# A change to a kernel

A Trainium2 kernel in raw Bass. Each change is traced through the code before it is run; then its result is given, and at the end why.

## The inputs

From the reference program:

~~~python
kernel_name = 'mk_decoder_preln_d1_seqx_r8_d7a0a1'
~~~

The reference program's inputs, by name, type and shape:

~~~text
x: float32 [8, 128, 512]
ctx_4096: float32 [8, 128, 512]
mask_BxSxS2_bk0: bool [8, 128, 128]
L0_attn_A_log: float32 [512, 16]
L0_attn_D: float32 [512]
L0_attn_x_proj_w: float32 [48, 512]
L0_attn_dt_proj_w: float32 [512, 16]
L0_attn_dt_proj_b: float32 [512]
L0_xattn_position_bias: float32 [32, 128, 128]
L0_xattn_ln_weight: float32 [512]
L0_xattn_w_q: float32 [4096, 512]
L0_xattn_w_k: float32 [4096, 512]
L0_xattn_w_v: float32 [4096, 512]
L0_xattn_w_out: float32 [512, 4096]
L0_ffn_W: float32 [512, 512]
L0_ffn_b: float32 [512]
L0_ffn_A: float32 [16, 16, 512]
L0_ffn_B: float32 [16, 512, 16]
L0_ffn_probs: float32 [16]
~~~

## The kernel

This version passes the check below. Parts that the changes do not touch are left out, as marked.

~~~python
from contextlib import ExitStack
import concourse.bass as bass
from concourse import mybir
F32 = mybir.dt.float32
F32R = mybir.dt.float32r
BF16 = mybir.dt.bfloat16
U8 = mybir.dt.uint8
ALU = mybir.AluOpType
ACT = mybir.ActivationFunctionType
AX_X = mybir.AxisListType.X
P = 128
B = 8
S = 128
D = 512
C = D // P
T = B * S
H = 32
N = 16
R = 16
RX = R + 2 * N
G = 4
NG = H // G
HB = B // 2
HT = HB * S
KP = 2 * G
STEPS = 2 * H
TRI = 3
NSTEP = N * C
E = 16
ER = E * 16 // P
WARM = 24
KY = 6
KZ = 10
SUMS = 2 * G + B
SPAN = 16
LEAD = 4
PER = 10
EPS = 1e-5
MASKED = -1e30
def decoder_layer(nc, a):
    k_dram = nc.dram_tensor("k_scratch", (STEPS, P, HT), F32, kind="Internal").ap()
    v_dram = nc.dram_tensor("v_scratch", (STEPS, P, HT), F32, kind="Internal").ap()
    xp_dram = nc.dram_tensor("xp_scratch", (2, N, T), F32, kind="Internal").ap()
    v_dram_g = v_dram.rearrange("(q h) p x -> q p h x", h=G)
    with ExitStack() as whole:
        def sb(stack, name, shape, dt=F32, side="left"):
            return stack.enter_context(nc.sbuf_tensor(name, shape, dt, side=side))
        acc = whole.enter_context(nc.psum_tensor("acc", [P, 4, 512], F32))
        misc = whole.enter_context(nc.psum_tensor("misc", [P, 4, 512], F32))
        psQ, psS, psT, psO = (misc[:, i, :] for i in range(4))
        b_ps = [bank.rearrange("p a t -> p (a t)") for bank in (acc[:, 2:4, :], misc[:, 0:2, :])]
        h_ps = misc[:, 2:4, :].rearrange("p a t -> p (a t)")
        base = sb(whole, "base", [P, B, D])
        ident = sb(whole, "ident", [P, P])
        maskadd = sb(whole, "maskadd", [P, B, S], BF16)
        anykey = sb(whole, "anykey", [P, B])
        lnw = sb(whole, "lnw", [P, C])
        stats = sb(whole, "stats", [P, B, 6])
        mv = sb(whole, "mv", [P, B, 2])
        var = sb(whole, "var", [P, 2 * B])
        rstd = sb(whole, "rstd", [P, 2 * B])
        tmp8 = sb(whole, "tmp8", [P, 2 * B])
        with ExitStack() as low:
            ctx_hi = sb(low, "ctx_hi", [P, C, T], F32R, "right")
            ctx_lo = sb(low, "ctx_lo", [P, C, T], F32R, "right")
            wraw = sb(low, "wraw", [P, C, G * P], F32, "right")
            wk_hi = sb(low, "wk_hi", [P, C, G * P], F32R, "right")
            wk_lo = sb(low, "wk_lo", [P, C, G * P], F32R, "right")
            wv_hi = sb(low, "wv_hi", [P, C, G * P], F32R, "right")
            wv_lo = sb(low, "wv_lo", [P, C, G * P], F32R, "right")
            kst = [sb(low, f"kst{i}", [P, HT], F32, "right") for i in range(2)]
# ... lines 72 to 109 left out
        pt_sb = [sb(whole, f"pt_sb{i}", [P, HB, S]) for i in pair]
        bias = [sb(whole, f"bias{i}", [P, S]) for i in pair]
        bm = [sb(whole, f"bm{i}", [P, HB, S]) for i in pair]
        negm = [sb(whole, f"negm{i}", [P, HB]) for i in pair]
# ... lines 114 to 120 left out
        def sem(name):
            return whole.enter_context(nc.semaphore(name))
# ... lines 123 to 133 left out
        ffn_in, out_stored = sem("ffn_in"), sem("out_stored")
        ident_set, ident_done, mask_done = sem("ident_set"), sem("ident_done"), sem("mask_done")
        ctx_hi_done, ctx_lo_done = sem("ctx_hi_done"), sem("ctx_lo_done")
        wk_hi_0, wk_lo_0 = sem("wk_hi_0"), sem("wk_lo_0")
        w_hi_done, w_lo_done = sem("w_hi_done"), sem("w_lo_done")
        k_done, k_evac, v_done, v_evac = sem("k_done"), sem("k_evac"), sem("v_done"), sem("v_evac")
        ln_var, ln_log, ln_exp = sem("ln_var"), sem("ln_log"), sem("ln_exp")
        ln1_done = sem("ln1_done")
# ... lines 142 to 151 left out
        wo_hi_done, wo_lo_done = sem("wo_hi_done"), sem("wo_lo_done")
        q_done, q_evac, s_done, sb_done = sem("q_done"), sem("q_evac"), sem("s_done"), sem("sb_done")
        bm_done = sem("bm_done")
        mx_done, exp_done, rec_done, recv_done = sem("mx_done"), sem("exp_done"), sem("rec_done"), sem("recv_done")
        p_ready, t_done, pt_evac, pv_done = sem("p_ready"), sem("t_done"), sem("pt_evac"), sem("pv_done")
        ot_hi_done, ot_lo_done, o_done, x2_done = sem("ot_hi_done"), sem("ot_lo_done"), sem("o_done"), sem("x2_done")
        eb_done, weff_ps, weff_sum = sem("eb_done"), sem("weff_ps"), sem("weff_sum")
        weff_hi_done, weff_lo_done = sem("weff_hi_done"), sem("weff_lo_done")
        ln3_done, bias_added, zf_ps = sem("ln3_done"), sem("bias_added"), sem("zf_ps")
        zf_hi_done, zf_lo_done, f_done, out_ready = sem("zf_hi_done"), sem("zf_lo_done"), sem("f_done"), sem("out_ready")
        dve_chain = sem("dve_chain")
        block = whole.enter_context(nc.Block())
        def pipeline(eng, step, behind=lambda g: None):
            for g in range(4):
                step(g, g, 0)
                behind(g)
            with eng.Fori(2, H // 2 - 1) as i:
                for p in pair:
                    step(2 * i + p, p, 0)
            for g in range(H - 2, H + 4):
                step(g, g, g // H)
            with eng.Fori(H // 2 + 2, H - 1) as i:
                for p in pair:
                    step(2 * i + p, p, 1)
            for g in range(STEPS - 2, STEPS + 3):
                step(g, g, 1)
        def known(g):
            return isinstance(g, int)
        def runs(g):
            return not known(g) or 0 <= g < STEPS
        def in_count(g, p, n):
            return n * (g // 2 + 1) if known(g) else n // 2 * (g - p) + n
        @block.sync
        def _(sp):
            for c in range(C):
                sp.dma_start(wraw[:, c], a["wk"][0][:, c]).then_inc(ctx_in[c], 16)
                sp.dma_start(ctx_raw[:, c], a["ctxT"][:, c]).then_inc(ctx_in[c], 16)
            for i in range(2):
                sp.dma_start(w_tok[:, HB * i:HB * (i + 1)],
                             a["x"][HB * i:HB * (i + 1)].rearrange("b t d -> t b d")).then_inc(x_in[i], 16)
            for dst, src in ((negA, "A_log"), (dskip, "D"), (dtb, "dt_b"), (xpw, "xp_w"), (dtw, "dt_w"), (lnw, "ln_w")):
                sp.dma_start(dst[:], a[src]).then_inc(params_in, 16)
            sp.dma_start(maskraw[:], a["mask"].rearrange("b q k -> q b k")).then_inc(params_in, 16)
            def k_store(g, j):
                sp.wait_ge(k_evac, KP * g + j + 1)
                sp.dma_start(k_dram[H * (j % 2) + G * g + j // 2], kst[j % 2][:]).then_inc(k_stored[j % 2], 16)
            def v_store(g, q):
                sp.wait_ge(v_evac, B * g + 2 * q + 2)
                sp.dma_start(v_dram_g[NG * (q // 2) + g, :, :, 2 * P * (q % 2):2 * P * (q % 2 + 1)],
                             vst[q % 2][:, :, :, :].rearrange("p h b d -> p h (b d)")).then_inc(v_stored[q % 2], 16)
            def load_w(w_of_group, c):
                sp.dma_start(wraw[:, c], w_of_group[:, c]).then_inc(wraw_in, 16)
            def k_group(g, more, start=3):
                for j in range(KP):
                    k_store(g, j)
                    if more and start <= j < start + C:
                        if j == start:
                            sp.wait_ge(w_lo_done, 2 * g + 1)
                        load_w(a["wk"][g + 1], j - start)
            def v_group(g, more):
                for q in range(4):
                    v_store(g, q)
                    if more and 1 <= q < 3:
                        if q == 1:
                            sp.wait_ge(w_lo_done, 2 * g + 2)
                        for c in range(2 * (q - 1), 2 * q):
                            load_w(a["wv"][g + 1], c)
            for c in range(C):
                sp.wait_ge(wk_lo_0, c + 1)
                load_w(a["wv"][0], c)
            k_group(0, True, KP - C)
            v_group(0, True)
            sp.wait_ge(dt_ps, C)
            sp.wait_ge(xp_stored, 16)
            sp.dma_start(base[:], a["x"].rearrange("b t d -> t b d")).then_inc(x_again, 16)
            with sp.Fori(1, NG - 1) as g:
                k_group(g, True)
                v_group(g, True)
            def load_wq(h, p):
                sp.dma_start(wq_raw[p][:], a["wq"][h]).then_inc(wq_in[p], 16)
            def load_kb(g, h, p):
                sp.dma_start(k_sb[p][:], k_dram[g]).then_inc(kb_in[p], 16)
                sp.dma_start(bias[p][:], a["pbias"][h]).then_inc(kb_in[p], 16)
            for j in range(KY):
                k_store(NG - 1, j)
            sp.wait_ge(y_ready, NSTEP)
            for g in range(2):
                load_wq(g, g)
            for j in range(KY, KP):
                k_store(NG - 1, j)
            v_store(NG - 1, 0)
            for i in range(2):
                sp.wait_ge(k_stored[i], 16 * KP // 2 * NG)
            sp.wait_ge(v_stored[1], 16 * 2 * (NG - 1))
            sp.wait_ge(v_stored[0], 16 * 2 * (NG - 1) + 16)
            sp.wait_ge(yt_ps, B)
            load_kb(0, 0, 0)
            def head(g, half):
                return g % H if known(g) else g - H * half
# ... lines 251 to 285 left out
                sp.wait_ge(out_ready, b + 1)
                sp.dma_start(a["out"][b], base[:, b]).then_inc(out_stored, 16)
            sp.wait_ge(out_stored, 16 * B)
        @block.tensor
        def _(pe):
            def three(out, w_hi, w_lo, m_hi, m_lo, first, last):
                pe.matmul(out, w_hi, m_hi, start=first, stop=False)
                pe.matmul(out, w_hi, m_lo, start=False, stop=False)
                return pe.matmul(out, w_lo, m_hi, start=False, stop=last)
            def k_part(j, bank, c):
                hd, half = slice(j // 2 * P, (j // 2 + 1) * P), slice(j % 2 * HT, (j % 2 + 1) * HT)
                return three(acc[:, bank], wk_hi[:, c, hd], wk_lo[:, c, hd], ctx_hi[:, c, half], ctx_lo[:, c, half],
                             c == 0, c == C - 1)
            def k_sum(g, j):
                if j < 2:
                    pe.wait_ge(v_evac, B * g + j - 1)
                else:
                    pe.wait_ge(k_evac, KP * g + j - 1)
                for c in range(C):
                    mm = k_part(j, j % 2, c)
                mm.then_inc(k_done, 1)
            def v_sum(g, b):
                if b < 2:
                    pe.wait_ge(k_evac, KP * g + KP - 1 + b)
                else:
                    pe.wait_ge(v_evac, B * g + b - 1)
                tok = slice(b * S, (b + 1) * S)
                for c in range(C):
                    mm = three(acc[:, b % 2], ctx_hi[:, c, tok], ctx_lo[:, c, tok], wv_hi[:, c], wv_lo[:, c],
                               c == 0, c == C - 1)
                mm.then_inc(v_done, 1)
            pe.wait_ge(ident_done, 1)
            for i in range(WARM):
                pe.transpose(misc[:, i % 4, 0:P], ident[:], ident[:])
            for c in range(C):
                pe.wait_ge(ctx_hi_done, c + 1)
                for j in range(4):
                    w_part, m_part = slice(j // 2 * P, (j // 2 + 1) * P), slice(j % 2 * HT, (j % 2 + 1) * HT)
                    pe.matmul(acc[:, j], wk_hi[:, c, w_part], ctx_hi[:, c, m_part], start=(c == 0), stop=False)
                pe.wait_ge(ctx_lo_done, c + 1)
                pe.wait_ge(wk_lo_0, c + 1)
                for j in range(4):
                    w_part, m_part = slice(j // 2 * P, (j // 2 + 1) * P), slice(j % 2 * HT, (j % 2 + 1) * HT)
                    pe.matmul(acc[:, j], wk_hi[:, c, w_part], ctx_lo[:, c, m_part], start=False, stop=False)
                    mm = pe.matmul(acc[:, j], wk_lo[:, c, w_part], ctx_hi[:, c, m_part], start=False, stop=(c == C - 1))
                    if c == C - 1:
                        mm.then_inc(k_done, 1)
            def k_sum_0(j):
                pe.wait_ge(k_evac, j - 3 if j < 6 else j - 1)
                for c in range(C):
                    mm = k_part(j, j % 2, c)
                mm.then_inc(k_done, 1)
            def dt_proj(c):
                if c >= 2:
                    pe.wait_ge(sp_abs, c - 1)
                for half in range(2):
                    mm = pe.matmul(misc[:, 2 * (c % 2) + half], dtw[:, c * P:(c + 1) * P],
                                   xp_sb[0:R, half * HT:(half + 1) * HT], start=True, stop=True)
                mm.then_inc(dt_ps, 1)
            def x_chunk(c):
                if c >= 2:
                    pe.wait_ge(xt_evac, c)
                for b in range(B):
                    if c == 0:
                        pe.wait_ge(ln1_done, b + 1)
                    mm = pe.transpose(misc[:, 2 * min(c, 1) + b // HB, b % HB * S:(b % HB + 1) * S],
                                      w_tok[:, b, c * P:(c + 1) * P], ident[:])
                mm.then_inc(xt_ps, 1)
            def x_proj(c):
                pe.wait_ge(xt_evac, c + 1)
                for half in range(2):
                    mm = pe.matmul(misc[0:RX, half], xpw[:, c], y[:, c, half * HT:(half + 1) * HT],
                                   start=(c == 0), stop=(c == C - 1))
                if c == C - 1:
                    mm.then_inc(xp_ps, 1)
            k_sum_0(4)
            k_sum_0(5)
            x_chunk(0)
            x_chunk(1)
            k_sum_0(6)
            x_chunk(2)
            pe.wait_ge(params_in, 16 * 7)
            x_proj(0)
            x_proj(1)
            x_chunk(3)
            x_proj(2)
            x_proj(3)
            k_sum_0(7)
            pe.wait_ge(w_lo_done, 1)
            v_sum(0, 0)
            pe.wait_ge(xp_evac, 1)
            for c in range(2):
                dt_proj(c)
            v_sum(0, 1)
            for c in range(2, C):
                dt_proj(c)
            for b in range(2, B):
                v_sum(0, b)
            def k_group(g, js):
                pe.wait_ge(w_lo_done, 2 * g)
                for j in js:
                    k_sum(g, j)
            def v_group(g, bs=range(B)):
                pe.wait_ge(w_lo_done, 2 * g + 1)
                for b in bs:
                    v_sum(g, b)
            with pe.Fori(1, NG - 1) as g:
                k_group(g, range(KP))
                v_group(g)
            def last_sums(js):
                for j in js:
                    if j in (0, KP):
                        pe.wait_ge(w_lo_done, 2 * (NG - 1) + j // KP)
                    if j < KP:
                        k_sum(NG - 1, j)
                    else:
                        v_sum(NG - 1, j - KP)
            last_sums(range(KY))
            pe.wait_ge(y_ready, NSTEP)
            for b in range(B):
                if b >= 4:
                    pe.wait_ge(x1_done, b - 3)
                for c in range(C):
                    mm = pe.transpose(misc[:, b % 4, c * P:(c + 1) * P], y[:, c, b * S:(b + 1) * S], ident[:])
                mm.then_inc(yt_ps, 1)
            last_sums(range(KY, KZ))
            for c in range(C):
                if c >= 2:
                    pe.wait_ge(z_lo_done, c - 1)
                for b in range(B):
                    if c == 0:
                        pe.wait_ge(zn_done, b + 1)
                    mm = pe.transpose(misc[:, 2 * (c % 2) + b // HB, b % HB * S:(b % HB + 1) * S],
                                      w_tok[:, b, c * P:(c + 1) * P], ident[:])
                mm.then_inc(zt_ps, 1)
                last_sums([KZ + c])
            pe.wait_ge(z_lo_done, C)
            def weff_sum_of(c):
                if c == 0:
                    pe.wait_ge(eb_done, ER)
                    pe.wait_ge(q_evac, STEPS)
                else:
                    pe.wait_ge(weff_sum, c)
                for e in range(ER):
                    mm = pe.matmul(psQ, ea_sb[:, e, c * P:(c + 1) * P], eb_sb[:, e], start=(e == 0), stop=(e == ER - 1))
                mm.then_inc(weff_ps, 1)
            def f_input(half, *free):
                bank = acc if half else misc
                for c in range(C):
                    pe.wait_ge(*free[c])
                    for b in range(HB):
                        if c == 0:
                            pe.wait_ge(ln3_done, half * HB + b + 1)
                        mm = pe.transpose(bank[:, c, b * S:(b + 1) * S], xn[:, half * HB + b, c * P:(c + 1) * P], ident[:])
                    mm.then_inc(zf_ps, 1)
            def step(g, par, half):
# ... lines 442 to 446 left out
                if runs(g):
                    tok = slice(half * HT, (half + 1) * HT)
                    pe.wait_ge(wq_lo_done, g + 1)
                    if not known(g) or g:
# ... lines 451 to 455 left out
                if runs(g - 2):
# ... lines 457 to 459 left out
                    for b in range(HB):
                        mm = pe.transpose(psT[:, b * S:(b + 1) * S], prob[p][:, b], ident[:])
                    mm.then_inc(t_done, 1)
                if runs(g - 1):
# ... lines 464 to 467 left out
                    for b in range(HB):
                        mm = pe.matmul(psS[:, b * S:(b + 1) * S], q_sb[1 - p][:, b * S:(b + 1) * S],
                                       k_sb[1 - p][:, b * S:(b + 1) * S], start=True, stop=True)
                    mm.then_inc(s_done, 1)
                if known(g) and STEPS <= g <= STEPS + 1:
                    weff_sum_of(2 * (g - STEPS) + 1)
                if runs(g - 3):
                    h = (g - 3) % H if known(g) else 1
                    q = 1 - p
                    if known(g) and g == 3:
                        pe.wait_ge(k_evac, KP * NG)
                        pe.wait_ge(v_evac, B * NG)
                    pe.wait_ge(ot_lo_done, g - 2)
                    pe.wait_ge(wo_lo_done, g - 2)
                    for b in range(HB):
                        tok = slice(b * S, (b + 1) * S)
                        if known(g) and g - 3 == H:
                            pe.wait_ge(x2_done, b + 1)
# ... lines 486 to 488 left out
                if runs(g - 2):
# ... lines 490 to 493 left out
                    for b in range(HB):
                        mm = pe.matmul(psO[:, b * S:(b + 1) * S], v_sb[p][:, b], pt_sb[p][:, b], start=True, stop=True)
                    mm.then_inc(pv_done, 1)
            def behind(g):
                if g == 1:
                    last_sums(range(KZ + C, SUMS))
            pipeline(pe, step, behind)
            for half in range(2):
                if half:
                    f_input(1, *((x2_done, HB + c + 1) for c in range(C)))
                for b in range(half * HB, (half + 1) * HB):
                    if half:
                        pe.wait_ge(out_ready, b - HB + 1)
                    tok = slice(b * S, (b + 1) * S)
                    for c in range(C):
                        if b == half * HB:
# ... lines 510 to 516 left out
        def _(act):
            def inverse_root(n, part):
                act.wait_ge(ln_var, n)
                act.activation(tmp8[:, part], var[:, part], ACT.Ln).then_inc(ln_log, 1)
                act.wait_ge(ln_log, n)
                act.activation(rstd[:, part], tmp8[:, part], ACT.Exp, scale=-0.5).then_inc(ln_exp, 1)
            def split_w(m, hi):
                act.wait_ge(wraw_in, 16 * C * m)
                act.activation(hi[:], wraw[:], ACT.Copy).then_inc(w_hi_done, 1)
            def k_copy(g, j, first=False):
                act.wait_ge(k_done, KP * g + j + 1)
                if not first or j >= 2:
                    act.wait_ge(k_stored[j % 2], 16 * (KP // 2 * g + j // 2))
                bank = j if first and j < 4 else j % 2
                act.activation(kst[j % 2][:], acc[:, bank], ACT.Copy).then_inc(k_evac, 1)
            def v_copy(g, b, first=False):
                act.wait_ge(v_done, B * g + b + 1)
                q = b // 2
                if not first or q >= 2:
                    act.wait_ge(v_stored[q % 2], 16 * (2 * g + q // 2))
                act.activation(vst[q % 2][:, :, b % 2], acc[:, b % 2].rearrange("p (h d) -> p h d", d=P),
                               ACT.Copy).then_inc(v_evac, 1)
            def dA_exp(n, c):
                act.wait_ge(da_free, C * n + c + 1)
                act.activation(dA[c % 2][:, :, 1:S], dt_[:, c].rearrange("p (b s) -> p b s", s=S)[:, :, 1:S],
                               ACT.Exp, scale=negA[:, c, n:n + 1]).then_inc(da_ready, 1)
            def load_bc(n):
                if n >= TRI:
                    act.wait_ge(prod_done, C * (n - TRI + 1))
                    act.wait_ge(b_ready, n - TRI + 1)
                elif n == 2:
                    act.wait_ge(sp_done, C)
                act.dma_start(bc[n % TRI][:], xp_dram[:, n].partition_broadcast(P)).then_inc(bc_in[n % TRI], 16)
            def b_copy(n):
                act.wait_ge(bc_in[n % TRI], 16 * (n // TRI + 1))
                if n >= 2:
                    act.wait_ge(dbx_done, C * (n - 1))
                act.activation(b_ps[n % 2], bc[n % TRI][:, 0], ACT.Copy).then_inc(b_ready, 1)
            def exps(done, upto):
                for j in range(done, upto):
                    n, c = j // C, j % C
                    dA_exp(n, c)
                    if c == 2 and n + 2 < N:
                        load_bc(n + 2)
                    if c == 3 and n + 1 < N:
                        b_copy(n + 1)
                return max(done, upto)
            def due(s):
                return min(NSTEP, max(0, LEAD + PER * s // SPAN))
            for c in range(C):
                act.wait_ge(ctx_in[c], 32)
                act.activation(wk_hi[:, c], wraw[:, c], ACT.Copy).then_inc(wk_hi_0, 1)
                act.activation(ctx_hi[:, c], ctx_raw[:, c], ACT.Copy).then_inc(ctx_hi_done, 1)
            act.wait_ge(ident_done, 1)
            act.activation(anykey[:, 0:1], ident[:, 0:1], ACT.Ln, bias=1.0)
            for j in range(2):
                k_copy(0, j, True)
            inverse_root(1, slice(0, B))
            for j in range(2, 5):
                k_copy(0, j, True)
            split_w(1, wv_hi)
            k_copy(0, 5, True)
            def x_copy(c):
                act.wait_ge(xt_ps, c + 1)
                act.activation(y[:, c].rearrange("p (h t) -> p h t", t=HT), misc[:, 2 * min(c, 1):2 * min(c, 1) + 2],
                               ACT.Copy).then_inc(xt_evac, 1)
            x_copy(0)
            x_copy(1)
            k_copy(0, 6, True)
            x_copy(2)
            x_copy(3)
            act.wait_ge(params_in, 16 * 7)
            act.activation(negA[:], negA[:], ACT.Exp).then_inc(a_exp, 1)
            act.wait_ge(a_exp, 1)
            act.activation(negA[:], negA[:], ACT.Copy, scale=-1.0).then_inc(a_neg, 1)
            act.wait_ge(xp_ps, 1)
            act.activation(xp_sb[0:RX, :].rearrange("p (h t) -> p h t", t=HT), misc[0:RX, 0:2], ACT.Copy).then_inc(xp_evac, 1)
            act.wait_ge(xp_evac, 1)
            act.dma_start(xp_dram.rearrange("a n t -> (a n) t"), xp_sb[R:RX, :]).then_inc(xp_stored, 16)
            k_copy(0, 7, True)
            split_w(2, wk_hi)
            v_copy(0, 0, True)
            def softplus_exp(c):
                act.wait_ge(sp_max, c + 1)
                act.activation(w[:, c].rearrange("p (h t) -> p h t", t=HT), misc[:, 2 * (c % 2):2 * (c % 2) + 2], ACT.Abs,
                               bias=dtb[:, c:c + 1]).then_inc(sp_abs, 1)
                act.wait_ge(sp_abs, c + 1)
                act.activation(w[:, c], w[:, c], ACT.Exp, scale=-1.0).then_inc(sp_exp, 1)
            def softplus_log(c):
                act.wait_ge(sp_exp, c + 1)
                act.activation(u[:, c], w[:, c], ACT.Ln, bias=1.0).then_inc(sp_log, 1)
            for n in range(2):
                act.wait_ge(xp_stored, 16)
                load_bc(n)
            softplus_exp(0)
            softplus_exp(1)
            v_copy(0, 1, True)
            softplus_exp(2)
            softplus_exp(3)
            softplus_log(0)
            v_copy(0, 2, True)
            softplus_log(1)
            softplus_log(2)
            softplus_log(3)
            v_copy(0, 3, True)
            b_copy(0)
            act.wait_ge(a_neg, 1)
            emitted = exps(0, 2)
            for c in range(C):
                act.wait_ge(u_done, c + 1)
                act.activation(y[:, c], y[:, c], ACT.Copy, scale=dskip[:, c:c + 1]).then_inc(y0_done, 1)
            for b in range(4, B):
                emitted = exps(emitted, due(b - B))
                v_copy(0, b, True)
            for g in range(1, NG):
                for i in range(SUMS if g < NG - 1 else KZ - 2):
                    if i == 1:
                        act.wait_ge(v_done, B * g)
                        split_w(2 * g + 1, wv_hi)
                    if i == KP and g < NG - 1:
                        act.wait_ge(k_done, KP * g + KP)
                        split_w(2 * g + 2, wk_hi)
                    emitted = exps(emitted, due(SPAN * (g - 1) + i))
                    if i < KP:
                        k_copy(g, i)
                    else:
                        v_copy(g, i - KP)
            def last_copies(js):
                for j in js:
                    if j < KP:
                        k_copy(NG - 1, j)
                    else:
                        v_copy(NG - 1, j - KP)
            inverse_root(2, slice(0, 2 * B))
            last_copies(range(KZ - 2, KZ))
            def split_wq(g, p):
                act.wait_ge(wq_in[p], in_count(g, p, 16))
                if not known(g) or g > 1:
                    act.wait_ge(q_done, g - 1)
                act.activation(wq_hi[p][:], wq_raw[p][:], ACT.Copy).then_inc(wq_hi_done, 1)
            def split_wo(g, p):
                act.wait_ge(wo_in[p], in_count(g, p, 16))
                if not known(g) or g > 1:
                    act.wait_ge(o_done, g - 1)
                act.activation(wo_hi[p][:], wo_raw[p][:], ACT.Copy).then_inc(wo_hi_done, 1)
            def z_split(c):
                act.wait_ge(zt_ps, c + 1)
                act.activation(z_hi[:, c].rearrange("p (h t) -> p h t", t=HT), misc[:, 2 * (c % 2):2 * (c % 2) + 2], ACT.Copy,
                               scale=lnw[:, c:c + 1]).then_inc(z_hi_done, 1)
# ... lines 666 to 669 left out
            def step(g, par, half):
# ... lines 671 to 682 left out
                if runs(g - 1):
                    q = 1 - p
                    act.wait_ge(mx_done, g)
                    for b in range(HB):
                        last = act.activation(prob[q][:, b], prob[q][:, b], ACT.Exp, bias=negm[q][:, b:b + 1],
                                              accum_out=psum[q][:, b:b + 1])
                    last.then_inc(exp_done, 1)
# ... lines 690 to 694 left out
                if known(g) and g == STEPS - 2:
                    inverse_root(3, slice(0, HB))
                if known(g) and g == STEPS:
                    high_weff(range(2))
            def high_weff(cs):
                for c in cs:
                    act.wait_ge(weff_sum, c + 1)
                    act.activation(weff_hi[:, c], ffn_w[:, c], ACT.Copy).then_inc(weff_hi_done, 1)
            def behind(g):
                if g == 1:
                    last_copies(range(KZ + C, SUMS))
            pipeline(act, step, behind)
            high_weff(range(3, C))
            for half in range(2):
                bank = acc if half else misc
                for c in range(C):
                    act.wait_ge(zf_ps, C * half + c + 1)
                    act.activation(zf_hi[:, c, half * HT:(half + 1) * HT], bank[:, c], ACT.Copy).then_inc(zf_hi_done, 1)
                if half == 0:
                    inverse_root(4, slice(HB, B))
        @block.vector
        def _(dve):
            links = [0]
            def link(ins):
                links[0] += 1
                ins.then_inc(dve_chain, 1)
                dve.wait_ge(dve_chain, links[0])
            def moments(tile, bs):
                for b in bs:
                    last = dve.bn_stats(stats[:, b], tile[:, b])
                link(last)
                for b in bs:
                    last = dve.bn_aggr(mv[:, b], stats[:, b])
                link(last)
            def refine(n, part):
                dve.wait_ge(ln_exp, n)
                link(dve.tensor_tensor(tmp8[:, part], rstd[:, part], rstd[:, part], ALU.mult))
                link(dve.tensor_tensor(tmp8[:, part], tmp8[:, part], var[:, part], ALU.mult))
                link(dve.tensor_scalar(tmp8[:, part], tmp8[:, part], -0.5, 1.5, ALU.mult, ALU.add))
                link(dve.tensor_tensor(rstd[:, part], rstd[:, part], tmp8[:, part], ALU.mult))
            def norm(out, tile, b):
                return dve.tensor_scalar(out, tile, mv[:, b, 0:1], rstd[:, b:b + 1], ALU.subtract, ALU.mult)
            for c in range(C):
                dve.wait_ge(ctx_hi_done, c + 1)
                dve.tensor_tensor(ctx_lo[:, c], ctx_raw[:, c], ctx_hi[:, c].bitcast(F32), ALU.subtract).then_inc(ctx_lo_done, 1)
            everyone = slice(0, B)
            for i in range(2):
                dve.wait_ge(x_in[i], 16)
                moments(w_tok, range(HB * i, HB * (i + 1)))
            dve.tensor_scalar(var[:, 0:B], mv[:, :, 1], EPS, None, ALU.add).then_inc(ln_var, 1)
            refine(1, everyone)
            for b in range(B):
                norm(w_tok[:, b], w_tok[:, b], b).then_inc(ln1_done, 1)
            dve.wait_ge(params_in, 16 * 7)
            dve.tensor_scalar(maskadd[:], maskraw[:], 1.0, -MASKED, ALU.subtract, ALU.mult).then_inc(mask_done, 1)
            dve.tensor_reduce(anykey[:], maskraw[:], AX_X, ALU.max).then_inc(mask_done, 1)
            def softplus_max(c):
                dve.wait_ge(dt_ps, c + 1)
                dve.tensor_scalar(dt_[:, c].rearrange("p (h t) -> p h t", t=HT), misc[:, 2 * (c % 2):2 * (c % 2) + 2],
                                  dtb[:, c:c + 1], 0.0, ALU.add, ALU.max).then_inc(sp_max, 1)
            def rest_of_one(c):
                e, v = w[:, c], v_tile[c]
                dve.wait_ge(sp_exp, c + 1)
                link(dve.tensor_scalar(v, e, 1.0, -1.0, ALU.add, ALU.add))
                dve.tensor_tensor(v, e, v, ALU.subtract).then_inc(sp_rest, 1)
            def softplus_sum(c):
                v = v_tile[c]
                dve.wait_ge(sp_rest, c + 1)
                dve.wait_ge(sp_log, c + 1)
                link(dve.tensor_tensor(v, v, u[:, c], ALU.add))
                dve.tensor_tensor(dt_[:, c], dt_[:, c], v, ALU.add).then_inc(sp_done, 1)
            v_tile = [dA[c][:, :, :].rearrange("p b s -> p (b s)") for c in range(2)] + [bc[2][:, c] for c in range(2)]
            softplus_max(0)
            softplus_max(1)
            rest_of_one(0)
            softplus_max(2)
            rest_of_one(1)
            softplus_max(3)
            rest_of_one(2)
            rest_of_one(3)
            for c in range(C):
                softplus_sum(c)
                if c < 2:
                    dve.wait_ge(sp_done, c + 1)
                    dve.memset(dA[c][:, :, 0:1], 0.0).then_inc(da_free, 1)
            for c in range(C):
                dve.wait_ge(sp_done, c + 1)
                dve.tensor_tensor(u[:, c], dt_[:, c], y[:, c], ALU.mult).then_inc(u_done, 1)
            def dbx(n, c):
                j = C * n + c
                if c == 0:
                    dve.wait_ge(b_ready, n + 1)
                if n == 0:
                    dve.wait_ge(u_done, c + 1)
                if j:
                    dve.wait_ge(prod_done, j)
                dve.tensor_tensor(h_ps, u[:, c], b_ps[n % 2], ALU.mult).then_inc(dbx_done, 1)
            def scan_step(n, c):
                j = C * n + c
                dve.wait_ge(da_ready, j + 1)
                dve.wait_ge(dbx_done, j + 1)
                dve.tensor_tensor_scan(h_ps, dA[c % 2][:, :, :].rearrange("p b s -> p (b s)"), h_ps, 0.0,
                                       ALU.mult, ALU.add).then_inc(da_free, 1)
            def times_c(n, c):
                j = C * n + c
                if c == 0:
                    dve.wait_ge(bc_in[n % TRI], 16 * (n // TRI + 1))
                if n:
                    dve.wait_ge(y_ready, j - C + 1)
                dve.wait_ge(da_free, j + 3)
                dve.tensor_tensor(w[:, c], h_ps, bc[n % TRI][:, 1], ALU.mult).then_inc(prod_done, 1)
# ... lines 806 to 823 left out
            dve.tensor_scalar(var[:, B:2 * B], mv[:, :, 1], 1.0 + EPS, EPS * EPS, ALU.mult, ALU.add).then_inc(ln_var, 1)
            refine(2, slice(0, 2 * B))
            for b in range(B):
                dve.tensor_scalar(w_tok[:, b], base[:, b], mv[:, b, 0:1], rstd[:, B + b:B + b + 1], ALU.subtract,
# ... lines 828 to 839 left out
            def step(g, par, half):
                p = par % 2
                if runs(g - 2):
# ... lines 843 to 845 left out
                    dve.wait_ge(rec_done, g - 1)
                    dve.tensor_tensor(rec[p][:], rec[p][:], anykey[:, sh * HB:(sh + 1) * HB], ALU.mult).then_inc(recv_done, 1)
                    dve.wait_ge(recv_done, g - 1)
                    dve.tensor_tensor(prob[p][:], prob[p][:], rec[p][:, :].unsqueeze(2).to_broadcast([P, HB, S]),
# ... lines 850 to 856 left out
                if runs(g - 1):
# ... lines 858 to 863 left out
                    dve.wait_ge(sb_done, g)
                    dve.tensor_reduce(negm[q][:], prob[q][:], AX_X, ALU.max, negate=True).then_inc(mx_done, 1)
                if known(g):
                    if g - 3 == H - 1:
# ... lines 868 to 881 left out
            def add_sums(half):
                dve.wait_ge(o_done, (half + 1) * H)
                for b in range(HB):
                    dve.tensor_tensor(base[:, half * HB + b], base[:, half * HB + b], acc[:, b], ALU.add).then_inc(x2_done, 1)
            def sum_weff(c):
                dve.wait_ge(weff_ps, c + 1)
                dve.tensor_tensor(ffn_w[:, c], ffn_w[:, c], psQ, ALU.add).then_inc(weff_sum, 1)
            def low_weff(cs):
                for c in cs:
                    dve.wait_ge(weff_hi_done, c + 1)
                    dve.tensor_tensor(weff_lo[:, c], ffn_w[:, c], weff_hi[:, c].bitcast(F32), ALU.subtract).then_inc(weff_lo_done, 1)
            def moments_3(half):
                part = slice(half * HB, (half + 1) * HB)
                dve.wait_ge(x2_done, (half + 1) * HB)
                moments(base, range(half * HB, (half + 1) * HB))
                dve.tensor_scalar(var[:, part], mv[:, part, 1], EPS, None, ALU.add).then_inc(ln_var, 1)
            def norm_3(bs):
                if bs[0] % HB == 0:
                    refine(3 + bs[0] // HB, slice(bs[0], bs[0] + HB))
                for b in bs:
                    norm(xn[:, b], base[:, b], b).then_inc(ln3_done, 1)
            def f_split(half):
                bank = acc if half else misc
                for c in range(C):
                    dve.wait_ge(zf_hi_done, C * half + c + 1)
                    dve.tensor_tensor(zf_lo[:, c, half * HT:(half + 1) * HT], bank[:, c],
                                      zf_hi[:, c, half * HT:(half + 1) * HT].bitcast(F32), ALU.subtract).then_inc(zf_lo_done, 1)
            def finish(bs):
                for b in bs:
                    dve.wait_ge(bias_added, b + 1)
                    dve.wait_ge(f_done, b + 1)
                    dve.tensor_tensor(base[:, b], base[:, b], misc[:, b % HB], ALU.add).then_inc(out_ready, 1)
# ... lines 914 to 923 left out
        def _(pool):
            pool.memset(ident[:], 0.0).then_inc(ident_set, 1)
            pool.wait_ge(ident_set, 1)
            pool.affine_select(out=ident[:], in_=ident[:], compare_op=ALU.not_equal, fill=1.0, base=0,
                               pattern=[[-1, P]], channel_multiplier=1).then_inc(ident_done, 1)
            for c in range(C):
                pool.wait_ge(wk_hi_0, c + 1)
                pool.tensor_tensor(wk_lo[:, c], wraw[:, c], wk_hi[:, c].bitcast(F32), ALU.subtract).then_inc(wk_lo_0, 1)
            def low_w(m, hi, lo):
                pool.wait_ge(w_hi_done, m)
                pool.tensor_tensor(lo[:], wraw[:], hi[:].bitcast(F32), ALU.subtract).then_inc(w_lo_done, 1)
            def add_y(j):
                c = j % C
                if j < C:
                    pool.wait_ge(y0_done, c + 1)
                pool.wait_ge(prod_done, j + 1)
                pool.tensor_tensor(y[:, c], y[:, c], w[:, c], ALU.add).then_inc(y_ready, 1)
            low_w(1, wv_hi, wv_lo)
            low_w(2, wk_hi, wk_lo)
            added = 0
            for m in range(3, 2 * NG):
                for j in range(added, LEAD + PER * (m - 3) // 2):
                    add_y(j)
                added = LEAD + PER * (m - 3) // 2
                low_w(m, wv_hi if m % 2 else wk_hi, wv_lo if m % 2 else wk_lo)
            for j in range(added, NSTEP):
                add_y(j)
            def low_wq(g, p):
                pool.wait_ge(wq_hi_done, g + 1)
                pool.tensor_tensor(wq_lo[p][:], wq_raw[p][:], wq_hi[p][:].bitcast(F32), ALU.subtract).then_inc(wq_lo_done, 1)
            low_wq(0, 0)
            def step(g, par, half):
# ... lines 956 to 958 left out
                if runs(g):
# ... lines 960 to 963 left out
                    if not known(g) or g >= 2:
                        pool.wait_ge(sb_done, g - 1)
                    pool.tensor_tensor(bm[p][:], bias[p][:, :].unsqueeze(1).to_broadcast([P, HB, S]),
                                       maskadd[:, sh * HB:(sh + 1) * HB], ALU.add).then_inc(bm_done, 1)
                if runs(g - 2):
                    pool.wait_ge(wo_hi_done, g - 1)
                    pool.tensor_tensor(wo_lo[p][:], wo_raw[p][:], wo_hi[p][:].bitcast(F32), ALU.subtract).then_inc(wo_lo_done, 1)
            def step_and_tail(g, par, half):
                step(g, par, half)
                if known(g) and g == H:
                    pool.wait_ge(ffn_in, 16 * 6)
                    for e in range(ER):
                        pool.tensor_scalar(eb_sb[:, e], eb_sb[:, e], eprob[:, e:e + 1], 1.0, ALU.mult, ALU.mult).then_inc(eb_done, 1)
                if known(g) and STEPS <= g <= STEPS + 1:
                    add_bias(0, range(2 * (g - STEPS), 2 * (g - STEPS) + 2))
            def add_bias(half, bs):
                pool.wait_ge(ln3_done, (half + 1) * HB)
                for b in bs:
                    b += half * HB
                    pool.tensor_tensor(base[:, b], base[:, b], ffn_b[:], ALU.add).then_inc(bias_added, 1)
            pipeline(pool, step_and_tail)
            add_bias(1, range(HB))
def kernel(**inputs):
# ... lines 987 to 990 left out
    def chunks(m):
        m = np.asarray(m)
        return m.reshape(m.shape[0] // P, P, -1).transpose(1, 0, 2)
    def groups(m, heads):
        m = np.asarray(m)
        return m.reshape(H // heads, heads * P, C, P).transpose(0, 3, 2, 1)
# ... lines 997 to 1019 left out
    for name, v in arrays.items():
        v = np.ascontiguousarray(v)
        given[f"in_{name}"] = v
        a[name] = nc.dram_tensor(f"in_{name}", v.shape, mybir.dt.from_np(v.dtype), kind="ExternalInput").ap()
    a["out"] = nc.dram_tensor("out_x", x.shape, F32, kind="ExternalOutput").ap()
# ... lines 1025 to 1028 left out
~~~

## The check

Each version is built for the chip and then run in the instruction-level simulator with its race detector on. The run must end, and the outputs must be finite and agree with the reference within bounds. A version can fail by a data race, a semaphore race, a deadlock, NaN or inf, wrong values, a read of memory that it has not written, or a refusal by the build. The simulator fills memory that was never written with NaN and refuses most reads of bytes that still belong to an earlier tile. The race detector takes semaphore waits and drains, with what follows from them, as order. Queue order serves between TensorE's matmuls and transposes, except in the row-tile case below; on another engine it does not order a compute instruction's write after an earlier compute instruction's read, whatever the distance. It also counts as data races, when nothing orders them, two engines on one PSUM bank and 32-partition quadrant, reads included; two matmuls from different row tiles of one tiling mode into one bank and quadrant; and two Pool instructions in which different Q7 cores both read or both write the same 16 partitions, the cores being counted from each operand's start partition. A wait on an engine's compute instruction covers its earlier compute instructions. Most reads of SBUF or PSUM bytes last written under another tensor's name are refused, padding included.

## Change 1, to the kernel above

~~~diff
--- before.py
+++ after.py
@@ -33,7 +33,7 @@
 KZ = 10
 SUMS = 2 * G + B
 SPAN = 16
-LEAD = 4
+LEAD = 6
 PER = 10
 EPS = 1e-5
 MASKED = -1e30
@@ -183,15 +183,18 @@
             return n * (g // 2 + 1) if known(g) else n // 2 * (g - p) + n
         @block.sync
         def _(sp):
-            for c in range(C):
+            def load_ctx(c):
                 sp.dma_start(wraw[:, c], a["wk"][0][:, c]).then_inc(ctx_in[c], 16)
                 sp.dma_start(ctx_raw[:, c], a["ctxT"][:, c]).then_inc(ctx_in[c], 16)
             for i in range(2):
                 sp.dma_start(w_tok[:, HB * i:HB * (i + 1)],
                              a["x"][HB * i:HB * (i + 1)].rearrange("b t d -> t b d")).then_inc(x_in[i], 16)
+            load_ctx(0)
             for dst, src in ((negA, "A_log"), (dskip, "D"), (dtb, "dt_b"), (xpw, "xp_w"), (dtw, "dt_w"), (lnw, "ln_w")):
                 sp.dma_start(dst[:], a[src]).then_inc(params_in, 16)
             sp.dma_start(maskraw[:], a["mask"].rearrange("b q k -> q b k")).then_inc(params_in, 16)
+            for c in range(1, C):
+                load_ctx(c)
             def k_store(g, j):
                 sp.wait_ge(k_evac, KP * g + j + 1)
                 sp.dma_start(k_dram[H * (j % 2) + G * g + j // 2], kst[j % 2][:]).then_inc(k_stored[j % 2], 16)
@@ -317,7 +320,7 @@
             pe.wait_ge(ident_done, 1)
             for i in range(WARM):
                 pe.transpose(misc[:, i % 4, 0:P], ident[:], ident[:])
-            for c in range(C):
+            def first_sums(c):
                 pe.wait_ge(ctx_hi_done, c + 1)
                 for j in range(4):
                     w_part, m_part = slice(j // 2 * P, (j // 2 + 1) * P), slice(j % 2 * HT, (j % 2 + 1) * HT)
@@ -358,28 +361,28 @@
                                    start=(c == 0), stop=(c == C - 1))
                 if c == C - 1:
                     mm.then_inc(xp_ps, 1)
-            k_sum_0(4)
-            k_sum_0(5)
+            first_sums(0)
             x_chunk(0)
             x_chunk(1)
-            k_sum_0(6)
-            x_chunk(2)
             pe.wait_ge(params_in, 16 * 7)
             x_proj(0)
+            x_chunk(2)
             x_proj(1)
             x_chunk(3)
             x_proj(2)
             x_proj(3)
-            k_sum_0(7)
-            pe.wait_ge(w_lo_done, 1)
-            v_sum(0, 0)
+            first_sums(1)
             pe.wait_ge(xp_evac, 1)
             for c in range(2):
                 dt_proj(c)
-            v_sum(0, 1)
-            for c in range(2, C):
-                dt_proj(c)
-            for b in range(2, B):
+            first_sums(2)
+            dt_proj(2)
+            first_sums(3)
+            dt_proj(3)
+            for j in range(4, KP):
+                k_sum_0(j)
+            pe.wait_ge(w_lo_done, 1)
+            for b in range(B):
                 v_sum(0, b)
             def k_group(g, js):
                 pe.wait_ge(w_lo_done, 2 * g)
@@ -563,28 +566,20 @@
                 return max(done, upto)
             def due(s):
                 return min(NSTEP, max(0, LEAD + PER * s // SPAN))
+            act.wait_ge(ident_done, 1)
+            act.activation(anykey[:, 0:1], ident[:, 0:1], ACT.Ln, bias=1.0)
             for c in range(C):
+                if c == 1:
+                    inverse_root(1, slice(0, B))
                 act.wait_ge(ctx_in[c], 32)
                 act.activation(wk_hi[:, c], wraw[:, c], ACT.Copy).then_inc(wk_hi_0, 1)
                 act.activation(ctx_hi[:, c], ctx_raw[:, c], ACT.Copy).then_inc(ctx_hi_done, 1)
-            act.wait_ge(ident_done, 1)
-            act.activation(anykey[:, 0:1], ident[:, 0:1], ACT.Ln, bias=1.0)
-            for j in range(2):
-                k_copy(0, j, True)
-            inverse_root(1, slice(0, B))
-            for j in range(2, 5):
-                k_copy(0, j, True)
-            split_w(1, wv_hi)
-            k_copy(0, 5, True)
             def x_copy(c):
                 act.wait_ge(xt_ps, c + 1)
                 act.activation(y[:, c].rearrange("p (h t) -> p h t", t=HT), misc[:, 2 * min(c, 1):2 * min(c, 1) + 2],
                                ACT.Copy).then_inc(xt_evac, 1)
-            x_copy(0)
-            x_copy(1)
-            k_copy(0, 6, True)
-            x_copy(2)
-            x_copy(3)
+            for c in range(C):
+                x_copy(c)
             act.wait_ge(params_in, 16 * 7)
             act.activation(negA[:], negA[:], ACT.Exp).then_inc(a_exp, 1)
             act.wait_ge(a_exp, 1)
@@ -593,9 +588,6 @@
             act.activation(xp_sb[0:RX, :].rearrange("p (h t) -> p h t", t=HT), misc[0:RX, 0:2], ACT.Copy).then_inc(xp_evac, 1)
             act.wait_ge(xp_evac, 1)
             act.dma_start(xp_dram.rearrange("a n t -> (a n) t"), xp_sb[R:RX, :]).then_inc(xp_stored, 16)
-            k_copy(0, 7, True)
-            split_w(2, wk_hi)
-            v_copy(0, 0, True)
             def softplus_exp(c):
                 act.wait_ge(sp_max, c + 1)
                 act.activation(w[:, c].rearrange("p (h t) -> p h t", t=HT), misc[:, 2 * (c % 2):2 * (c % 2) + 2], ACT.Abs,
@@ -605,27 +597,35 @@
             def softplus_log(c):
                 act.wait_ge(sp_exp, c + 1)
                 act.activation(u[:, c], w[:, c], ACT.Ln, bias=1.0).then_inc(sp_log, 1)
+            softplus_exp(0)
+            softplus_exp(1)
             for n in range(2):
                 act.wait_ge(xp_stored, 16)
                 load_bc(n)
-            softplus_exp(0)
-            softplus_exp(1)
-            v_copy(0, 1, True)
             softplus_exp(2)
             softplus_exp(3)
+            k_copy(0, 0, True)
+            k_copy(0, 1, True)
             softplus_log(0)
-            v_copy(0, 2, True)
             softplus_log(1)
+            split_w(1, wv_hi)
             softplus_log(2)
             softplus_log(3)
-            v_copy(0, 3, True)
+            k_copy(0, 2, True)
+            k_copy(0, 3, True)
+            act.wait_ge(k_evac, 4)
             b_copy(0)
             act.wait_ge(a_neg, 1)
             emitted = exps(0, 2)
+            k_copy(0, 4, True)
+            k_copy(0, 5, True)
             for c in range(C):
                 act.wait_ge(u_done, c + 1)
                 act.activation(y[:, c], y[:, c], ACT.Copy, scale=dskip[:, c:c + 1]).then_inc(y0_done, 1)
-            for b in range(4, B):
+            k_copy(0, 6, True)
+            k_copy(0, 7, True)
+            split_w(2, wk_hi)
+            for b in range(B):
                 emitted = exps(emitted, due(b - B))
                 v_copy(0, b, True)
             for g in range(1, NG):
@@ -734,7 +734,7 @@
                 link(dve.tensor_tensor(rstd[:, part], rstd[:, part], tmp8[:, part], ALU.mult))
             def norm(out, tile, b):
                 return dve.tensor_scalar(out, tile, mv[:, b, 0:1], rstd[:, b:b + 1], ALU.subtract, ALU.mult)
-            for c in range(C):
+            def low_ctx(c):
                 dve.wait_ge(ctx_hi_done, c + 1)
                 dve.tensor_tensor(ctx_lo[:, c], ctx_raw[:, c], ctx_hi[:, c].bitcast(F32), ALU.subtract).then_inc(ctx_lo_done, 1)
             everyone = slice(0, B)
@@ -742,9 +742,12 @@
                 dve.wait_ge(x_in[i], 16)
                 moments(w_tok, range(HB * i, HB * (i + 1)))
             dve.tensor_scalar(var[:, 0:B], mv[:, :, 1], EPS, None, ALU.add).then_inc(ln_var, 1)
+            low_ctx(0)
             refine(1, everyone)
             for b in range(B):
                 norm(w_tok[:, b], w_tok[:, b], b).then_inc(ln1_done, 1)
+            for c in range(1, C):
+                low_ctx(c)
             dve.wait_ge(params_in, 16 * 7)
             dve.tensor_scalar(maskadd[:], maskraw[:], 1.0, -MASKED, ALU.subtract, ALU.mult).then_inc(mask_done, 1)
             dve.tensor_reduce(anykey[:], maskraw[:], AX_X, ALU.max).then_inc(mask_done, 1)
~~~

### Trace

**Step 1. The hunks.**
- `LEAD` goes from 4 to 6. It is used by ACT's `due` and by Pool's `add_y` schedule, and touches `da_ready`, `prod_done`, `y_ready`, `w_lo_done`.
- SP: `x` loads go first, then `load_ctx(0)`, the parameters, `load_ctx(1..3)`. Touches `w_tok`, `wraw`, `ctx_raw`, `ctx_in`, `x_in`, `params_in`.
- PE: the first K loop becomes `first_sums(c)`, interleaved with `x_chunk`, `x_proj`, `dt_proj`. Touches `acc` banks 0-3 and `misc` banks 0-3.
- ACT: the Ln warm-up and `inverse_root(1)` move up; `x_copy` and softplus come before the K copies. `act.wait_ge(k_evac, 4)` is added before `b_copy(0)`, and `v_copy(0, b)` moves to one loop over `range(B)`.
- DVE: `low_ctx(0)` sits before `refine(1)`, `low_ctx(1..3)` after the norms.

**Step 2. SP start.** Each `ctx_in[c]` still receives two increments of 16, and ACT waits for 32. `params_in` still receives seven. The load destinations `ctx_raw`, `w_tok` and `maskraw` are allocated in left-out lines, so whether any of them overlap cannot be judged. The wv loads still wait for `wk_lo_0`, which Pool raises after reading `wraw[:, c]`, itself after `wk_hi_0`. That closes the overwrite of `wraw`.

**Step 3. Can the early PE order collide in `misc`?** `x_chunk(0)` fills banks 0,1 and `x_chunk(1)` banks 2,3. `x_proj(0)` writes banks 0,1 after `xt_evac` 1. `x_chunk(2)` writes banks 2,3 after `pe.wait_ge(xt_evac, c)` with c = 2. `x_chunk(3)` waits for 3. `x_proj(3)` waits for 4, so banks 2,3 are free before `dt_proj(1)`. `dt_proj(0)` is behind `xp_evac` 1. `dt_proj(2)` waits for `sp_abs` 1, `dt_proj(3)` for 2, and ACT's Abs follows `sp_max`, so both readers are covered.

**Step 4. `acc` banks.** `first_sums` keeps four accumulation groups open in banks 0-3, one per bank. The matmuls interleaved among them write `misc`, so no start flag clears their bits; the Trainium skill's PSUM page puts a zero region at one bank. `k_sum_0(4)` waits for `k_evac` 1, (5) for 2, (6) for 5, (7) for 6: each is the copy that empties its bank. `v_sum(0, 0)` waits for 7 and `v_sum(0, 1)` for 8.

Could `b_copy(0)` write `acc` banks 2,3 too early? PE's last write there is covered by `k_done` 3 and 4, and ACT's own reads by the new `act.wait_ge(k_evac, 4)`. Closed.

**Step 5. Does the early chain of engines cycle?** DVE raises `ln_var` after the moments, then `low_ctx(0)` needs `ctx_hi_done` 1, which ACT raises before its `inverse_root(1)`. `refine(1)` then finds `ln_exp` 1. ACT goes on to ctx chunks 1-3 and `x_copy`, for which PE needs only `first_sums(0)` and `ln1_done`. ACT's `xp_ps` wait is met by `x_proj(3)`, ahead of `first_sums(1)`. `sp_max` needs DVE past `low_ctx(3)`, which needs only ACT's earlier copies. `dt_proj(3)` needs `sp_abs` 2. `k_copy(0, 0)` needs `first_sums(3)`, which precedes `dt_proj(3)` on PE. There is no cycle.

The Ln warm-up writes `anykey[:, 0:1]`; DVE's reduce into `anykey` comes after its `ln_exp` 1 wait, which covers that earlier ACT instruction.

**Step 6. `split_w`.** `split_w(1)` needs `wraw_in` 64, from loads that wait only for `wk_lo_0`. In `k_group(0, True, KP - C)`, SP waits for `w_lo_done` 1 at j = 4, and `split_w(1)` is issued before `k_copy(0, 4)`. `split_w(2)` follows `k_copy(0, 7)`, hence `k_done` 8, so `wk_hi` is no longer read. Closed.

**Step 7. ACT with LEAD = 6.** `due(-8)` = 6 - 5 = 1, so `exps(2, 1)` is empty and returns 2. `due(-1)` = 6 - 1 = 5. `due(0)` = 6. At g = 1, i = 8, `due(8)` = 11. `due` is capped by `min(NSTEP, ...)`, and NSTEP = 16 * 4 = 64, so `da_ready` ends at 64 at most.

**Step 8. Pool with LEAD = 6.** The loop is `for m in range(3, 2 * NG)` with NG = 32 // 4 = 8, so m runs 3 to 15.
- m = 3: `range(0, 6)`. `add_y(5)` needs `prod_done` 6; ACT reaches six exps at g = 1, i = 0, before `split_w(3)`.
- m = 4: `range(6, 11)`. ACT emits exp 10 at i = 8, right after `split_w(4)`, which does not need Pool's `low_w(4)`. Fine.
- m = 14: upper bound 6 + 110 // 2 = 61.
- m = 15: upper bound 6 + 120 // 2 = 66. This bound has no cap.

With LEAD = 4 the last bound was 4 + 60 = 64, exactly NSTEP. Now Pool runs `add_y(61)` to `add_y(65)` before `low_w(15)`.

**Step 9. Can `add_y(64)` pass?** It executes `pool.wait_ge(prod_done, 65)`. The printed increment of `prod_done` is in `times_c`, one per (n, c). The loop calling it is left out (lines 806 to 823). Yet a 65th product through `times_c` would need `da_free` 67: two memsets plus 65 scans. Scan 64 waits for `da_ready` 65, and step 7 caps that at 64. So the count stops at 64 and the wait is never met.

**Step 10. What stops with it.** `low_w(15)` comes after this wait on Pool, so `w_lo_done` stays at 14. PE's `last_sums` at j = KP waits for 2 * 7 + 1 = 15 before V of the last group. `k_copy` and Y work may finish, but the V sums, their stores and attention cannot. The trailing `for j in range(added, NSTEP)` becomes `range(66, 64)`, which is empty, but it is never reached.

**Step 11. Weighing.** The reordering of steps 2 to 6 shows no race in the printed lines, with overlap of the left-out allocations unjudged. The uncapped Pool bound is certain on every schedule: a wait for `prod_done` 65 against 64 increments. The forecast is a hang on Pool, with PE stuck behind it on `w_lo_done` 15.

Verdict before the run: it deadlocks (chance of passing: 2 in 100).

### Result

The version deadlocked.

~~~text
DeadlockException: Deadlock detected!
simulate(): machine quiescent with 14 timeline(s) still parked — deadlock:
  The program has branches, so an instruction said to be still to come may never run.
  Core 0: PL is stuck at I-4806 (TensorTensor, kernel.py:943): prod_done (Sem164) is 64 and must be >= 65. Everything found on this core that adds to it has run; DVE I-4128 (TensorTensor, kernel.py:808) is the last in program order.
  Core 0: PE is stuck at I-1249 (EventSemaphore, just before kernel.py:295): w_lo_done (Sem135) is 14 and must be >= 15. PL I-4810 (TensorTensor, 
~~~

## Trying a fix

Steps 8 and 9 found it: Pool's `prod_done` is 64 where `add_y(64)` asks 65, and PE's `w_lo_done` is 14 where 15 is needed (step 10). `LEAD = 6` set it off; Pool's bound needs the cap at `NSTEP` that `due` already has.

~~~diff
--- before.py
+++ after.py
@@ -946,7 +946,8 @@
             added = 0
             for m in range(3, 2 * NG):
-                for j in range(added, LEAD + PER * (m - 3) // 2):
+                upto = min(NSTEP, LEAD + PER * (m - 3) // 2)
+                for j in range(added, upto):
                     add_y(j)
-                added = LEAD + PER * (m - 3) // 2
+                added = upto
                 low_w(m, wv_hi if m % 2 else wk_hi, wv_lo if m % 2 else wk_lo)
             for j in range(added, NSTEP):
~~~

At m = 15 Pool now runs `add_y(61)` to `add_y(63)`, whose highest wait is `prod_done` 64, then `low_w(15)`. ACT has emitted all 64 exps before `split_w(15)`, so no new cycle forms, and `y_ready` still ends at 64. The trailing range is empty. The remaining risk is an overlap of tensors allocated in left-out lines, or a fault in the attention part that the hang kept hidden; the change leaves that part alone. Chance of passing: 88 in 100.

The patched version passed the check.

The run confirms that the cap at `NSTEP` clears the hang: Pool gets past its last adds and the whole program, attention included, ends with values in bounds (the patched version was not run on a chip). It adds no wait and no order. `LEAD = 6` and all the reorderings stay, so it cures the fault and gives up no part of the change. The printed lines show no other uncapped use of `LEAD`.

## Why change 1 failed

The deciding rule comes from the code: a wait above the total of all increments cannot be met, on any schedule. What protected the uncapped Pool loop in the passing kernel was arithmetic alone: 4 + 60 is exactly `NSTEP`. A chip would hang too, since the Trainium skill's page on debugging hangs names unsatisfiable semaphore waits as a cause; that is not run.

The trace in hindsight. Steps 8 to 10 decided it, and they hold. Two side phrases are too broad. Step 1 puts softplus before the K copies, though the `softplus_log` calls follow `k_copy(0, 0, True)` and `k_copy(0, 1, True)`. Step 5 says that PE needs only `first_sums(0)` and `ln1_done` for `x_copy`, though `x_chunk(2)` also lies behind `pe.wait_ge(params_in, 16 * 7)`, whose loads wait for nothing.

Step 9 rested partly on left-out lines for the loop that calls `times_c`; the message settles that, with the adders of `prod_done` all run. Step 2 left open whether moved loads overlap in left-out allocations. The patched version keeps those reorderings and passes, so they raise no fault in the check. Its pass likewise bears out the closures of steps 3 to 6. The trace named no second fault, and the run showed none.

To carry over. When a constant that sets a lead between engines is raised, evaluate every loop bound built from it at the last trip and compare it with the total number of increments. A cap on one engine's schedule does not cap the other's.
